# Start-up of the decoder layer: finer input loads, four-slot layernorm statistics computed two tiles at a time, and normalisation split between the Scalar and Vector engines

A Trainium2 kernel in raw Bass, reviewed for correctness before it was run.

## The reference

~~~python
import numpy as np
import jax
import jax.numpy as jnp
def _softmax(x, axis=-1):
    return jax.nn.softmax(x, axis=axis)
def _gelu(x):
    return jax.nn.gelu(x, approximate=True)
def _silu(x):
    return jax.nn.silu(x)
def _sigmoid(x):
    return jax.nn.sigmoid(x)
def _layernorm(x, axis=-1, eps=1e-05):
    m = jnp.mean(x, axis=axis, keepdims=True)
    v = jnp.var(x, axis=axis, keepdims=True)
    return (x - m) / jnp.sqrt(v + eps)
def _scatter_add(tgt, idx, src, axis=0):
    return tgt.at[idx].add(src)
def _segment_sum(src, seg, n):
    return jax.ops.segment_sum(src, seg, n)
kernel_name = 'mk_decoder_preln_d1_seqx_r4_7cb0f6'
def setup_inputs(seed: int=0):
    np.random.seed(seed)
    _w = jnp.asarray
    def _rec_inputs():
        import jax
        import jax.numpy as jnp
        _rk = jax.random.key(seed)
        x = -0.000125 + 0.9999 * jax.random.normal(jax.random.fold_in(_rk, 1), (2, 1024, 256), jnp.float32)
        _lenS = 1024 - jax.random.randint(jax.random.fold_in(_rk, 7), (2,), 0, max(1, 1024 // 4) + 1, jnp.int32)
        _lenS2 = 77 - jax.random.randint(jax.random.fold_in(_rk, 8), (2,), 0, max(1, 77 // 4) + 1, jnp.int32)
        _ctx_768P = jax.random.normal(jax.random.fold_in(_rk, 11), (2, 16, 192), jnp.float32)
        _ctx_768c = jax.random.dirichlet(jax.random.fold_in(_rk, 511), 0.3 * jnp.ones((16,), jnp.float32), (2, 77))
        _ctx_768t = jnp.einsum('bsk,bkd->bsd', _ctx_768c, _ctx_768P)
        _ctx_768t = _ctx_768t * jax.lax.rsqrt(jnp.mean(jnp.square(_ctx_768t)) + 1e-12) * 0.953939
        ctx_768 = 0.00272024 + 0.999456 * (_ctx_768t + 0.3 * jax.random.normal(jax.random.fold_in(_rk, 611), (2, 77, 192), jnp.float32))
        return (x, ctx_768)
    x, ctx_768 = _rec_inputs()
    def _L0_attn_setup():
        import jax, jax.numpy as jnp
        import numpy as np
        DIM = 256
        H = 16
        DH = DIM // H
        NF = 64
        EPS = 1e-06
        key = jax.random.key(seed)
        ks = jax.random.split(key, 10)
        B, L = (4, 1024)
        s = 1.0 / np.sqrt(DIM)
        x = jax.random.normal(ks[0], (B, L, DIM), dtype=jnp.float32)
        Wq = jax.random.normal(ks[1], (DIM, DIM), dtype=jnp.float32) * s
        Wk = jax.random.normal(ks[2], (DIM, DIM), dtype=jnp.float32) * s
        Wv = jax.random.normal(ks[3], (DIM, DIM), dtype=jnp.float32) * s
        Wo = jax.random.normal(ks[4], (DIM, DIM), dtype=jnp.float32) * s
        bq = jax.random.normal(ks[5], (DIM,), dtype=jnp.float32) * s
        bk = jax.random.normal(ks[6], (DIM,), dtype=jnp.float32) * s
        bv = jax.random.normal(ks[7], (DIM,), dtype=jnp.float32) * s
        bo = jax.random.normal(ks[8], (DIM,), dtype=jnp.float32) * s
        Wrf = jax.random.normal(ks[9], (1, H, DH, NF), dtype=jnp.float32)
        return {'x': x, 'Wq': Wq, 'bq': bq, 'Wk': Wk, 'bk': bk, 'Wv': Wv, 'bv': bv, 'Wo': Wo, 'bo': bo, 'Wrf': Wrf}
    _L0_attn_all = _L0_attn_setup()
    _L0_attn_in = {k: v for k, v in _L0_attn_all.items() if k in ('Wq', 'bq', 'Wk', 'bk', 'Wv', 'bv', 'Wo', 'bo', 'Wrf')}
    del _L0_attn_all
    def _L0_xattn_setup():
        import jax, jax.numpy as jnp
        import numpy as np
        N_HEADS = 8
        D_EMBED = 256
        D_CROSS = 192
        D_HEAD = D_EMBED // N_HEADS
        key = jax.random.key(seed)
        ks = jax.random.split(key, 10)
        B, SQ, SKV = (8, 1024, 77)
        scale_e = 1.0 / np.sqrt(D_EMBED)
        scale_c = 1.0 / np.sqrt(D_CROSS)
        return {'x': jax.random.normal(ks[0], (B, SQ, D_EMBED), dtype=jnp.float32), 'y': jax.random.normal(ks[1], (B, SKV, D_CROSS), dtype=jnp.float32), 'Wq': jax.random.normal(ks[2], (D_EMBED, D_EMBED), dtype=jnp.float32) * scale_e, 'bq': jnp.zeros((D_EMBED,), dtype=jnp.float32), 'Wk': jax.random.normal(ks[3], (D_CROSS, D_EMBED), dtype=jnp.float32) * scale_c, 'bk': jnp.zeros((D_EMBED,), dtype=jnp.float32), 'Wv': jax.random.normal(ks[4], (D_CROSS, D_EMBED), dtype=jnp.float32) * scale_c, 'bv': jnp.zeros((D_EMBED,), dtype=jnp.float32), 'Wo': jax.random.normal(ks[5], (D_EMBED, D_EMBED), dtype=jnp.float32) * scale_e, 'bo': jnp.zeros((D_EMBED,), dtype=jnp.float32)}
    _L0_xattn_all = _L0_xattn_setup()
    _L0_xattn_in = {k: v for k, v in _L0_xattn_all.items() if k in ('Wq', 'bq', 'Wk', 'bk', 'Wv', 'bv', 'Wo', 'bo')}
    del _L0_xattn_all
    def _L0_ffn_setup():
        import jax, jax.numpy as jnp
        import numpy as np
        B, N, DIM = (2, 512, 256)
        HEADS, DIM_HEAD, EXPERTS = (8, 64, 8)
        SCALE = DIM_HEAD ** (-0.5)
        key = jax.random.key(seed)
        ks = jax.random.split(key, 6)
        dim_inner = HEADS * DIM_HEAD
        return {'x': jax.random.normal(ks[0], (B, N, DIM), jnp.float32), 'w_q': jax.random.normal(ks[1], (DIM, dim_inner), jnp.float32) * 0.02, 'w_k': jax.random.normal(ks[2], (DIM, dim_inner), jnp.float32) * 0.02, 'w_gate': jax.random.normal(ks[3], (DIM, HEADS * EXPERTS), jnp.float32) * 0.02, 'value_experts': jax.random.normal(ks[4], (EXPERTS, HEADS, DIM, DIM_HEAD), jnp.float32) * 0.02, 'output_experts': jax.random.normal(ks[5], (EXPERTS, HEADS, DIM_HEAD, DIM), jnp.float32) * 0.02}
    _L0_ffn_all = _L0_ffn_setup()
    _L0_ffn_in = {k: v for k, v in _L0_ffn_all.items() if k in ('w_q', 'w_k', 'w_gate', 'value_experts', 'output_experts')}
    del _L0_ffn_all
    return {'x': x, 'ctx_768': ctx_768, 'L0_attn_Wq': _L0_attn_in['Wq'], 'L0_attn_bq': _L0_attn_in['bq'], 'L0_attn_Wk': _L0_attn_in['Wk'], 'L0_attn_bk': _L0_attn_in['bk'], 'L0_attn_Wv': _L0_attn_in['Wv'], 'L0_attn_bv': _L0_attn_in['bv'], 'L0_attn_Wo': _L0_attn_in['Wo'], 'L0_attn_bo': _L0_attn_in['bo'], 'L0_attn_Wrf': _L0_attn_in['Wrf'], 'L0_xattn_Wq': _L0_xattn_in['Wq'], 'L0_xattn_bq': _L0_xattn_in['bq'], 'L0_xattn_Wk': _L0_xattn_in['Wk'], 'L0_xattn_bk': _L0_xattn_in['bk'], 'L0_xattn_Wv': _L0_xattn_in['Wv'], 'L0_xattn_bv': _L0_xattn_in['bv'], 'L0_xattn_Wo': _L0_xattn_in['Wo'], 'L0_xattn_bo': _L0_xattn_in['bo'], 'L0_ffn_w_q': _L0_ffn_in['w_q'], 'L0_ffn_w_k': _L0_ffn_in['w_k'], 'L0_ffn_w_gate': _L0_ffn_in['w_gate'], 'L0_ffn_value_experts': _L0_ffn_in['value_experts'], 'L0_ffn_output_experts': _L0_ffn_in['output_experts']}
def reference(x, ctx_768, L0_attn_Wq, L0_attn_bq, L0_attn_Wk, L0_attn_bk, L0_attn_Wv, L0_attn_bv, L0_attn_Wo, L0_attn_bo, L0_attn_Wrf, L0_xattn_Wq, L0_xattn_bq, L0_xattn_Wk, L0_xattn_bk, L0_xattn_Wv, L0_xattn_bv, L0_xattn_Wo, L0_xattn_bo, L0_ffn_w_q, L0_ffn_w_k, L0_ffn_w_gate, L0_ffn_value_experts, L0_ffn_output_experts):
    import jax
    import jax.numpy as jnp
    def _L0_attn_ref(x, Wq, bq, Wk, bk, Wv, bv, Wo, bo, Wrf):
        import jax, jax.numpy as jnp
        import numpy as np
        DIM = 256
        H = 16
        DH = DIM // H
        NF = 64
        EPS = 1e-06
        B, L, _ = x.shape
        W0 = Wrf[0]
        def split_heads(y):
            return y.reshape(B, L, H, DH).transpose(0, 2, 1, 3)
        q = split_heads(x @ Wq.T + bq)
        k = split_heads(x @ Wk.T + bk)
        v = split_heads(x @ Wv.T + bv)
        logits = jnp.einsum('bhld,hdf->bhlf', k, W0) - 0.5 * jnp.sum(k * k, axis=-1, keepdims=True)
        alpha = jax.nn.softmax(logits.reshape(B, H, L * NF), axis=2)
        alpha = alpha.reshape(B, H, L, NF)
        N = jnp.einsum('bhlf,bhld->bhfd', alpha, v)
        D = jnp.sum(alpha, axis=2)
        phi = jax.nn.softmax(jnp.einsum('bhld,hdf->bhlf', q, W0), axis=-1)
        num = jnp.einsum('bhlf,bhfd->bhld', phi, N)
        den = jnp.einsum('bhlf,bhf->bhl', phi, D)
        out = num / (den[..., None] + EPS)
        ctx = out.transpose(0, 2, 1, 3).reshape(B, L, DIM)
        return ctx @ Wo.T + bo
    def _L0_xattn_ref(x, y, Wq, bq, Wk, bk, Wv, bv, Wo, bo):
        import jax, jax.numpy as jnp
        import numpy as np
        N_HEADS = 8
        D_EMBED = 256
        D_CROSS = 192
        D_HEAD = D_EMBED // N_HEADS
        B, SQ, _ = x.shape
        q = x @ Wq + bq
        k = y @ Wk + bk
        v = y @ Wv + bv
        q = q.reshape(B, SQ, N_HEADS, D_HEAD).transpose(0, 2, 1, 3)
        k = k.reshape(B, -1, N_HEADS, D_HEAD).transpose(0, 2, 1, 3)
        v = v.reshape(B, -1, N_HEADS, D_HEAD).transpose(0, 2, 1, 3)
        scale = 1.0 / jnp.sqrt(jnp.asarray(D_HEAD, dtype=q.dtype))
        weight = jnp.einsum('bhqd,bhkd->bhqk', q, k) * scale
        weight = jax.nn.softmax(weight, axis=-1)
        out = jnp.einsum('bhqk,bhkd->bhqd', weight, v)
        out = out.transpose(0, 2, 1, 3).reshape(B, SQ, D_EMBED)
        return out @ Wo + bo
    def _L0_ffn_ref(x, w_q, w_k, w_gate, value_experts, output_experts):
        import jax, jax.numpy as jnp
        import numpy as np
        B, N, DIM = (2, 512, 256)
        HEADS, DIM_HEAD, EXPERTS = (8, 64, 8)
        SCALE = DIM_HEAD ** (-0.5)
        b, n, _ = x.shape
        q = (x @ w_q).reshape(b, n, HEADS, DIM_HEAD).transpose(0, 2, 1, 3)
        k = (x @ w_k).reshape(b, n, HEADS, DIM_HEAD).transpose(0, 2, 1, 3)
        gates = jax.nn.sigmoid((x @ w_gate).reshape(b, n, HEADS, EXPERTS).transpose(0, 2, 1, 3))
        sel = jnp.argmax(gates, axis=-1)
        gm = jax.nn.one_hot(sel, EXPERTS, dtype=x.dtype) * gates
        values = jnp.einsum('bhne,ehdk,bnd->bhnk', gm, value_experts, x)
        sim = jnp.einsum('bhid,bhjd->bhij', q * SCALE, k)
        causal_mask = jnp.triu(jnp.ones((n, n), dtype=bool), 1)
        sim = jnp.where(causal_mask, jnp.finfo(sim.dtype).min, sim)
        attn = jax.nn.softmax(sim, axis=-1)
        out = jnp.einsum('bhij,bhjk->bhik', attn, values)
        out = jnp.einsum('bhne,ehkd,bhnk->bhnd', gm, output_experts, out)
        return out.sum(axis=1)
    x = x + _L0_attn_ref(_layernorm(x, axis=-1), L0_attn_Wq, L0_attn_bq, L0_attn_Wk, L0_attn_bk, L0_attn_Wv, L0_attn_bv, L0_attn_Wo, L0_attn_bo, L0_attn_Wrf)
    x = x + _L0_xattn_ref(_layernorm(x, axis=-1), ctx_768, L0_xattn_Wq, L0_xattn_bq, L0_xattn_Wk, L0_xattn_bk, L0_xattn_Wv, L0_xattn_bv, L0_xattn_Wo, L0_xattn_bo)
    x = x + _L0_ffn_ref(_layernorm(x, axis=-1), L0_ffn_w_q, L0_ffn_w_k, L0_ffn_w_gate, L0_ffn_value_experts, L0_ffn_output_experts)
    return x
_drawn_inputs = setup_inputs
def setup_inputs(seed=0):
    import zlib
    import numpy as np
    out = dict(_drawn_inputs(seed))
    spreads = {'L0_xattn_bq': (0.0, 0.368),
     'L0_xattn_bk': (0.0, 0.8),
     'L0_xattn_bv': (0.0, 0.1),
     'L0_xattn_bo': (0.0, 0.1)}
    factors = {'L0_ffn_w_q': 8.0,
     'L0_ffn_w_k': 8.0,
     'L0_ffn_w_gate': 5.841,
     'L0_ffn_value_experts': 5.367,
     'L0_ffn_output_experts': 5.423}
    for name, (base, spread) in spreads.items():
        noise = np.random.default_rng([zlib.crc32(name.encode()), seed]).standard_normal(out[name].shape)
        drawn = base * np.exp(spread * noise) if base else spread * noise
        out[name] = jnp.asarray(drawn.astype(out[name].dtype))
    for name, factor in factors.items():
        out[name] = (out[name] * factor).astype(out[name].dtype)
    return out
~~~

## The kernel before

This version passed the check below.

Parts that the change does not touch are left out, as marked.

~~~python
import concourse.bass as bass
from concourse import mybir
from contextlib import ExitStack
def decoder_layer(nc: bass.Bass, d, out: bass.AP):
    fp32 = mybir.dt.float32
    fp32r = mybir.dt.float32r
    bf16 = mybir.dt.bfloat16
    u32 = mybir.dt.uint32
    ALU = mybir.AluOpType
    ACT = mybir.ActivationFunctionType
    AX = mybir.AxisListType
    ACROSS_MAX = bass.bass_isa.ReduceOp.max
    P = 128
    B, S, D = d["x"].shape
    TT = S // P
    CH = 512
    NC = S // CH
    TC = CH // P
    DA = D // P
    HALF = P // 2
    H1, HD1, NF = 16, 16, 64
    V1W = HD1 + 1
    PAIRS1 = H1 // 2
    WIN = 3 * 2 * V1W
    EPS_LN = 1e-5
    H2, HD2 = 8, 32
    DCP, SKV = d["ctxT"].shape[0], d["ctxT"].shape[2] // B
# ... lines 28 to 38 left out
    HK = H3 * HD3
    G = H3 * E3
    BLOCKS = [(c, j) for c in range(NC) for j in range(TC * (c + 1))]
    NB = len(BLOCKS)
    NEP = E3 * PAIRS3
    RING = 4
    LAG = 2
    SLOTS = 2
    MASKS = 4
    SUMMED = [(0, 0), (0, 1), (0, 2), (1, 0), (0, 3), (1, 1), (1, 2), (1, 3)]
    SUMMED += [(e, p) for e in range(2, E3) for p in range(PAIRS3)]
    LAST_OF = {e: max(n for n, (x, _) in enumerate(SUMMED) if x == e) for e in range(E3)}
    GW = G + H3
    ctx = ExitStack()
    with ctx:
        def sb(name, shape, dt=fp32):
            return ctx.enter_context(nc.sbuf_tensor(name, shape, dt))
        X = sb("X", [P, B, TT, D])
        WkT, WqT, WvT, WoT = (sb(n, [P, DA, D]) for n in ("WkT", "WqT", "WvT", "WoT"))
        W0 = sb("W0", [P, DA, H1 // DA * NF])
        W2q, W2o = sb("W2q", [P, DA, D]), sb("W2o", [P, DA, D])
        Wg = sb("Wg", [P, DA, 96])
        expert = sb("expert", [P, 4 * D])
        expert_hi, expert_lo = (sb(n, [P, SLOTS, 4 * D], fp32r) for n in ("expert_hi", "expert_lo"))
        W3_hi, W3_lo = (sb(n, [P, 2, DA, HK], fp32r) for n in ("W3_hi", "W3_lo"))
        wide_hi, wide_lo = (sb(n, [P, DA, S], fp32r) for n in ("wide_hi", "wide_lo"))
        cols = sb("cols", [P, 8])
        rows = sb("rows", [P, 3, D])
        const = sb("const", [P, 2 * P + 96 + G + E3])
        ident = const[:, 0:P]
        eps_blk = const[:, P:2 * P]
        head_of = const[:, 2 * P:2 * P + 96]
        pick_f = const[:, 2 * P + 96:2 * P + 96 + G]
        iota_e = const[:, 2 * P + 96 + G:]
        ident_b = sb("ident_b", [P, P], bf16)
        neg = sb("neg", [P, 2, P], bf16)
        kblk = sb("kblk", [P, B, DA, 4 * SKV])
        vblk = sb("vblk", [P, B, K2C, WIDE2])
        xT = sb("xT", [P, DA, S])
        xn = sb("xn", [P, 2, D])
        st = sb("st", [P, 2, 6])
        mv = sb("mv", [P, 2, 2])
        ve = sb("ve", [P, 2, 1])
        minus_half = sb("minus_half", [P, 1])
        rstd = sb("rstd", [P, 2, 1])
        shift = sb("shift", [P, 2, 1])
        top = sb("top", [P, 2, H1])
        rc = sb("rc", [P, 2, H1])
        N1_at = lambda k: min(max(0, k - 1), PAIRS1 - 3) * 2 * V1W
        REGION = 15960
        region = sb("region", [P, REGION])
        at = [0]
        def view(words):
            v = region[:, at[0]:at[0] + words]
            at[0] += words
            assert at[0] <= REGION, at
            return v
        W2k = view(2 * D)[0:DCP].rearrange("p (i n) -> p i n", i=2)
        W2v = view(2 * D)[0:DCP].rearrange("p (i n) -> p i n", i=2)
        ctxT = view(2 * B * SKV)[0:DCP].rearrange("p (i n) -> p i n", i=2)
        v2 = expert[0:SKV, 0:B * H2 * V2W].rearrange("p (b h w) -> p b h w", b=B, h=H2)
        bv2 = view(D)
        neg_f = view(2 * P).rearrange("p (i s) -> p i s", i=2)
        at[0] = 0
        E1 = view(TT * H1 * NF).rearrange("p (t n) -> p t n", t=TT)
# ... lines 104 to 128 left out
        PT = view(RING * CH).rearrange("p (n s) -> p n s", n=RING)
# ... lines 130 to 140 left out
        rden = view(S)
        kst, kx, qq, qx = ([sb(f"{n}{i}", [P, S], fp32r) for i in range(2)]
                           for n in ("kst", "kx", "qq", "qx"))
        o_lo = lambda p: (wide_hi, wide_lo)[p // 2][:, p % 2, :]
        gb = sb("gb", [P, S])
        hot_T = gb[0:G, :].bitcast(bf16)[:, 0:S]
        gate_T = gb[G:GW, :]
        hot_rows = nc.dram_tensor("hot_rows", (B, G, S), bf16, kind="Internal").ap()
        gate_rows = nc.dram_tensor("gate_rows", (B, H3, S), fp32, kind="Internal").ap()
        halves_kept = nc.dram_tensor("halves_kept", (2 * E3, 2, P, 4 * D), fp32, kind="Internal").ap()
        ps = ctx.enter_context(nc.psum_tensor("ps", [P, 8, CH], fp32))
        PER = dict(
            var_ready=3 * TT, rstd_ready=3 * TT, shift_ready=3 * TT, ve_ready=3 * TT, xn_ready=3 * TT, xnT_ps=3 * TT, xT_ready=3 * TT, bias_added=2 * TT,
            k_ps=2 * NC, k_sb=2 * NC, q_ps=2 * NC, q_sb=2 * NC, v_ps=TT, v_sb=TT, kk_sb=1, kk_ps=1,
            fk_ps=TT, mk_ready=DA * TT, fk_sub=TT, e_ready=TT, ak_top_ready=1, k_max_ready=1, ak_ready=1, w_ready=1, wv_ready=1,
# ... lines 156 to 160 left out
            val_ps=TT * E3, val_a=TT, val_v=TT * (E3 - 1), v3_ready=TT + 1,
            qk_ps=PAIRS3 * 2 * NC, qk_sb=PAIRS3 * 2 * NC,
            qq_ready=2 * H3, kst_ready=2 * H3, qx_ready=H3, kx_ready=H3, o_sb=2 * H3 * NC, o_round=PAIRS3 * NC + 1, o_lo_ready=PAIRS3 * NC + 1,
            s_ps=H3 * NB, s_max=H3 * NB, tile_max=H3, mxT_ps=H3, m_row=H3,
            st_ps=H3 * NB, pt_ready=H3 * NB, av_used=H3 * NB, oT_ready=PAIRS3 * NC + 1,
            mo_hi_ready=NEP, mo_lo_ready=NEP,
            x_lo=TT, windows_clear=1, piece_hi=2 * E3, piece_lo=2 * E3, mo_used=NEP, out_ready=TC,
        )
        sem = {n: ctx.enter_context(nc.semaphore(n)) for n in PER}
        (const_in, cols_in, rows_in, kv_in, x_first, x_second, x_next, front_in, later_in, w3_in, expert_in,
         v2_placed, stored, cleared, blocks_clear, casts, w3_hi, w3_lo, c2k_ps, c2v_ps, c2k_sb, c2v_sb, dve_step) = (
            ctx.enter_context(nc.semaphore(n)) for n in (
                "const_in", "cols_in", "rows_in", "kv_in", "x_first", "x_second", "x_next", "front_in", "later_in",
                "w3_in", "expert_in", "v2_placed", "stored", "cleared", "blocks_clear", "casts", "w3_hi", "w3_lo",
                "c2k_ps", "c2v_ps", "c2k_sb", "c2v_sb", "dve_step"))
        rows_kept, gates_in = (ctx.enter_context(nc.semaphore(n)) for n in ("rows_kept", "gates_in"))
        mask_in = [ctx.enter_context(nc.semaphore(f"mask_in{i}")) for i in range(MASKS)]
        piece_kept, piece_in = ([ctx.enter_context(nc.semaphore(f"{n}{i}")) for i in range(SLOTS)]
                                for n in ("piece_kept", "piece_in"))
        block = ctx.enter_context(nc.Block())
        def until(eng, name, b, k):
            if b * PER[name] + k > 0:
                eng.wait_ge(sem[name], b * PER[name] + k)
        SETUP = 7
        LOADS_KV, LOADS_FRONT, LOADS_LATER = 5, 4, 4
        N1_RUNS = [(0, 1, 0), (1, PAIRS1 - 1, 2 * V1W), (PAIRS1 - 1, PAIRS1, 4 * V1W)]
        PIECES = 2 * E3
        V2_RUNS = [(h, max(h * SKV, c * P), min((h + 1) * SKV, (c + 1) * P), c)
                   for c in range(K2C) for h in range(FIRST2[c], FIRST2[c] + HEADS2[c])]
        SPLIT_AT = (3, 8)
        ROUND_AT = {(5, 4): 0, (5, 6): 1, (5, 8): 2, (5, 10): 3, (6, 6): 4, (7, 6): 5}
        PARTS = [(p, c * CH, (c + 1) * CH) for p in range(PAIRS3) for c in range(NC)]
        PARTS[-1:] = [(PAIRS3 - 1, CH, CH + CH // 2), (PAIRS3 - 1, CH + CH // 2, S)]
        STATS_AT = {3 * t + 2: t for t in range(TT)}
        APPLY_AT = {3 * t + 4: t for t in range(TT)}
        TURN_AT = {3 * t + 5: t for t in range(TT)}
        QUERIES_AT = {3: (0,), 4: (1,), 7: (2, 3)}
        OFFSET = (0, 10)
        VALUES_AT = OFFSET[1] + TT + 1
        LAST = VALUES_AT + TT
        GATES_AT, GATE_BANK = (VALUES_AT + 2, VALUES_AT + 5), (6, 5)
        SCORES = [(t, c) for t in range(TT) for c in range(t // TC + 1)]
        SCORES_AT = {3: (0, 1, 2), 4: (3, 4), 5: (5, 6), 6: (7, 8), 7: (9, 10), 8: (11,)}
        MAX_ROW_AT = 9
        PROJECT_AT = (3, 5, 7, 10)
        SUM_BANK = (3, 7)
        MAX_BANKS = 3
        max_bank = lambda h, m: ((4, 5, 7) if h == 0 else (0, 1, 2))[m % MAX_BANKS]
        PROJECT_FIRST, SCORES_FIRST = 4 * TT, 5 * TT + 4
        ENDS = [sum(TC * (k + 1) for k in range(c + 1)) for c in range(NC)]
        def row_bank(b, a, t):
            return 7 if a else 3 if b else 2 + t % 2
        def due(s, lag):
            return [(a, s - OFFSET[a] - lag) for a in range(2) if 0 <= s - OFFSET[a] - lag < TT]
        def piece_used(eng, b, q):
# ... lines 216 to 219 left out
        def piece_here(eng, b, q):
            if b == 0 and q < E3:
                until(eng, "piece_lo", 0, q + 1)
            else:
                eng.wait_ge(piece_in[q % SLOTS], 32 * ((b * PIECES + q - E3) // SLOTS + 1))
        @block.sync
        def _(sp):
            xv = d["x"].rearrange("b (t p) e -> b p t e", p=P)
            ov = out.rearrange("b (t p) e -> b p t e", p=P)
            sp.dma_start(X[:, 0, 0:TC, :], xv[0, :, 0:TC, :]).then_inc(x_first, 16)
            sp.dma_start(const[:, :], d["const"]).then_inc(const_in, 16)
            sp.dma_start(X[:, 0, TC:TT, :], xv[0, :, TC:TT, :]).then_inc(x_second, 16)
            sp.dma_start(rows[:, :, :], d["rows"]).then_inc(rows_in, 16)
            for w, n in ((W2k, "W2k"), (W2v, "W2v"), (ctxT, "ctxT"), (bv2, "bv2"), (neg_f, "neg_f")):
                sp.dma_start(w, d[n]).then_inc(kv_in, 16)
            sp.dma_start(cols[:, :], d["cols"]).then_inc(cols_in, 16)
            for w, n in ((WkT, "WkT"), (WqT, "WqT"), (WvT, "WvT"), (W0, "W0")):
                sp.dma_start(w[:, :, :], d[n]).then_inc(front_in, 16)
            for w, n in ((WoT, "WoT"), (W2q, "W2q"), (W2o, "W2o"), (Wg, "Wg")):
                sp.dma_start(w[:, :, :], d[n]).then_inc(later_in, 16)
            sp.dma_start(X[:, 1, :, :], xv[1]).then_inc(x_next, 16)
            sp.wait_ge(blocks_clear, 2)
            sp.wait_ge(c2v_sb, B)
            for bb in range(B):
                for h, r0, r1, c in V2_RUNS:
                    w0 = (h - FIRST2[c]) * V2W
                    sp.dma_start(vblk[r0 - c * P:r1 - c * P, bb, c, w0:w0 + V2W],
                                 v2[r0 - h * SKV:r1 - h * SKV, bb, h, :]).then_inc(v2_placed, 16)
            sp.wait_ge(v2_placed, 16 * B * len(V2_RUNS))
            sp.dma_start(expert[:, :], d["W3q"]).then_inc(w3_in, 16)
            sp.wait_ge(w3_lo, 1)
            sp.dma_start(expert[:, :], d["W3k"]).then_inc(w3_in, 16)
            sp.wait_ge(w3_lo, 2)
            def keep_rows(b):
# ... lines 254 to 260 left out
            def fetch_mask(b, n):
                e, p = SUMMED[n]
                for i in range(2):
                    row = (2 * p + i) * E3 + e
                    sp.dma_start(masks[i * HALF:(i + 1) * HALF, n % MASKS, :],
                                 hot_rows[b, row:row + 1, :].broadcast_to([HALF, S])
                                 ).then_inc(mask_in[n % MASKS], 16)
            for q in range(PIECES):
                until(sp, "piece_lo", 0, q)
                sp.dma_start(expert[:, :], d["value_experts" if q < E3 else "output_experts"][:, q % E3, :]
                             ).then_inc(expert_in, 16)
                if q == SLOTS:
                    keep_rows(0)
# ... lines 274 to 316 left out
        def _(pool):
            cleared_so_far = [0]
            def clear(what, value):
                pool.memset(what, value).then_inc(cleared, 1)
                cleared_so_far[0] += 1
                pool.wait_ge(cleared, cleared_so_far[0])
            clear(minus_half[:, :], -0.5)
            def piece_low(b, q):
                g = b * PIECES + q
                until(pool, "piece_hi", b, q + 1)
                pool.tensor_tensor(expert_lo[:, g % SLOTS, :], expert[:, :],
                                   expert_hi[:, g % SLOTS, :].bitcast(fp32), ALU.subtract
                                   ).then_inc(sem["piece_lo"], 1)
                until(pool, "piece_lo", b, q + 1)
            def queries_low(b, h):
                i, own = h % 2, HALF * (h % 2)
                until(pool, "qq_ready", b, 2 * h + 1)
                if h >= 2:
                    until(pool, "st_ps", b, (h - 1) * NB)
                pool.tensor_tensor(qx[i][own:own + HALF, :], raw[own:own + HALF, 0, :],
                                   qq[i][own:own + HALF, :].bitcast(fp32), ALU.subtract
                                   ).then_inc(sem["qx_ready"], 1)
                until(pool, "qx_ready", b, h + 1)
            for b in range(B):
                def rstd_of(b, a, t):
                    i, idx = t % 2, a * TT + t
                    until(pool, "var_ready", b, idx + 1)
                    if idx >= 2:
                        until(pool, "xn_ready", b, idx - 1)
                    pool.tensor_scalar(ve[:, i, :], mv[:, i, 1:2], EPS_LN, None, ALU.add
                                       ).then_inc(sem["ve_ready"], 1)
                    until(pool, "ve_ready", b, idx + 1)
                    pool.tensor_tensor(rstd[:, i, :], ve[:, i, :], minus_half[:, :],
                                       ALU.pow).then_inc(sem["rstd_ready"], 1)
                    until(pool, "rstd_ready", b, idx + 1)
                    pool.tensor_scalar(shift[:, i, :], mv[:, i, 0:1], rstd[:, i, 0:1], -1.0,
                                       ALU.mult, ALU.mult).then_inc(sem["shift_ready"], 1)
                    until(pool, "shift_ready", b, idx + 1)
                def add_bias(b, a, t):
                    until(pool, "xn_ready", b, a * TT + t + 1)
                    if b + a + t == 0:
                        pool.wait_ge(rows_in, 16)
                    pool.tensor_tensor(X[:, b, t, :], X[:, b, t, :], rows[:, 1 + a, :],
                                       ALU.add).then_inc(sem["bias_added"], 1)
                    until(pool, "bias_added", b, a * TT + t + 1)
                def norm_step(b, a, s):
                    if s < TT:
                        rstd_of(b, a, s)
                    if s and a < 2:
                        add_bias(b, a, s - 1)
                if b == 0:
                    for t in range(TT):
                        rstd_of(b, 0, t)
                    for t in range(TT):
                        add_bias(b, 0, t)
                    for i in range(2):
                        oth = HALF * (1 - i)
                        clear(qx[i][oth:oth + HALF, :].bitcast(fp32), 0.0)
                        clear(kx[i][oth:oth + HALF, :].bitcast(fp32), 0.0)
                        clear(kx[i][oth:oth + TT, :].bitcast(fp32), 1.0)
                until(pool, "oT_ready", b, 0)
                pool.memset(N1w, 0.0).then_inc(sem["windows_clear"], 1)
                until(pool, "windows_clear", b, 1)
                if b == 0:
                    for i in range(2):
                        pool.wait_ge(w3_hi, i + 1)
                        pool.tensor_tensor(W3_lo[:, i].rearrange("p a n -> p (a n)"), expert[:, :],
                                           W3_hi[:, i].rearrange("p a n -> p (a n)").bitcast(fp32), ALU.subtract
                                           ).then_inc(w3_lo, 1)
                        pool.wait_ge(w3_lo, i + 1)
# ... lines 387 to 401 left out
                for t in range(TT):
                    until(pool, "val_v", b, TT * (E3 - 2) + t + 1)
                    pool.tensor_tensor(V3_heads[:, t], V3_heads[:, t],
                                       gtop[:, t, :].rearrange("p (a i) -> p a i", i=2).unsqueeze(3)
                                       .broadcast_to([P, PAIRS3, 2, HD3]), ALU.mult).then_inc(sem["v3_ready"], 1)
                    until(pool, "v3_ready", b, t + 2)
                def outputs_low(k):
                    p, c0, c1 = PARTS[k]
                    until(pool, "o_round", b, k + 1)
                    pool.tensor_tensor(o_lo(p)[:, c0:c1], oT[:, p, c0:c1], o_lo(p)[:, c0:c1].bitcast(fp32),
                                       ALU.subtract).then_inc(sem["o_lo_ready"], 1)
                    until(pool, "o_lo_ready", b, k + 1)
                for h in range(H3):
# ... lines 415 to 425 left out
                    if b + 1 < B and n in STATS_AT:
                        norm_step(b + 1, 0, STATS_AT[n])
                    if b + 1 < B and n == max(APPLY_AT):
                        norm_step(b + 1, 0, TT)
        @block.scalar
        def _(act):
            def copy(dst, src, name):
                act.activation(dst, src, ACT.Copy).then_inc(sem[name], 1)
            def norm_apply(b, a, t):
                i, idx = t % 2, a * TT + t
                until(act, "shift_ready", b, idx + 1)
                if idx >= 2:
                    until(act, "xnT_ps", b, idx - 1)
                act.activation(xn[:, i, :], X[:, b, t, :], ACT.Identity, bias=shift[:, i, 0:1],
                               scale=rstd[:, i, 0:1]).then_inc(sem["xn_ready"], 1)
            def norm_evac(b, a, t):
                until(act, "xnT_ps", b, a * TT + t + 1)
                if a == 2:
                    act.activation(wide_hi[:, :, t * P:(t + 1) * P],
                                   ps[:, 7, 0:D].rearrange("p (a s) -> p a s", a=DA), ACT.Copy)
                copy(xT[:, :, t * P:(t + 1) * P],
                     ps[:, row_bank(b, a, t), 0:D].rearrange("p (a s) -> p a s", a=DA), "xT_ready")
            def biased(dst, n, bank, col, ready, name, b):
                c, half = n // 2, n % 2
                until(act, ready, b, n + 1)
                act.activation(dst[:, half, c * CH:(c + 1) * CH], ps[:, bank + n % 2, :], ACT.Identity,
                               bias=cols[:, col + half:col + half + 1]).then_inc(sem[name], 1)
            def piece_high(b, q):
                g = b * PIECES + q
                act.wait_ge(expert_in, 16 * (g + 1))
                if SLOTS <= q < E3 + SLOTS:
                    piece_used(act, b, q - SLOTS)
                if q >= SLOTS:
                    act.wait_ge(piece_kept[q % SLOTS], 32 * (q // SLOTS))
                copy(expert_hi[:, g % SLOTS, :], expert[:, :], "piece_hi")
            for t in range(TT):
                norm_apply(0, 0, t)
                if t:
                    norm_evac(0, 0, t - 1)
            norm_evac(0, 0, TT - 1)
            act.wait_ge(cols_in, 16)
            act.wait_ge(blocks_clear, 2)
            act.wait_ge(c2k_ps, 1)
            for bb in range(B):
                for a in range(DA):
                    for h in range(4):
                        r = HD2 * h
                        last = act.activation(kblk[r:r + HD2, bb, a, h * SKV:(h + 1) * SKV],
                                              ps[r:r + HD2, a, bb * SKV:(bb + 1) * SKV], ACT.Identity,
                                              bias=cols[r:r + HD2, 6 + a:7 + a])
                last.then_inc(c2k_sb, 1)
            for b in range(B):
                for n in range(2 * NC):
# ... lines 479 to 481 left out
                for t in range(TT):
# ... lines 483 to 486 left out
                    if b == 0 and t in (1, 4):
                        i = t // 4
                        act.wait_ge(w3_in, 16 * (i + 1))
                        act.activation(W3_hi[:, i].rearrange("p a n -> p (a n)"), expert[:, :], ACT.Copy
                                       ).then_inc(w3_hi, 1)
# ... lines 492 to 611 left out
                for n in range(NEP):
                    if b + 1 < B and n in APPLY_AT:
                        norm_apply(b + 1, 0, APPLY_AT[n])
                    if b + 1 < B and n in TURN_AT:
                        norm_evac(b + 1, 0, TURN_AT[n])
        @block.vector
        def _(dve):
            steps = [0]
            def step(ins):
                steps[0] += 1
                ins.then_inc(dve_step, 1)
                dve.wait_ge(dve_step, steps[0])
            def norm_stats(b, a, t):
                i, idx = t % 2, a * TT + t
                step(dve.bn_stats(st[:, i, :], X[:, b, t, :]))
                if idx >= 2:
                    until(dve, "shift_ready", b, idx - 1)
                dve.bn_aggr(mv[:, i, :], st[:, i, :]).then_inc(sem["var_ready"], 1)
            dve.memset(kblk[:, :, :, :], 0.0).then_inc(blocks_clear, 1)
            dve.memset(vblk[:, :, :, :], 0.0).then_inc(blocks_clear, 1)
            dve.wait_ge(x_first, 16)
            for t in range(TT):
                if t == TC:
                    dve.wait_ge(x_second, 16)
                norm_stats(0, 0, t)
            dve.wait_ge(const_in, 16)
            dve.wait_ge(kv_in, 16 * LOADS_KV)
            dve.tensor_copy(ident_b[:, :], ident).then_inc(casts, 1)
            dve.tensor_copy(neg[:, :, :], neg_f).then_inc(casts, 1)
            step(dve.memset(v2[:, :, :, HD2:V2W], 1.0))
            for bb in range(B):
                dve.wait_ge(c2v_ps, bb + 1)
                dve.tensor_tensor(v2[:, bb, :, 0:HD2],
                                  ps[0:SKV, 6 + bb, 0:D].rearrange("p (h k) -> p h k", h=H2),
                                  bv2[0:SKV].rearrange("p (h k) -> p h k", h=H2),
                                  ALU.add).then_inc(c2v_sb, 1)
            for b in range(B):
                step(dve.memset(V1_all, 1.0))
                for t in range(TT):
                    f = ps[:, 2 - 2 * (t % 2):4 - 2 * (t % 2), :].rearrange("p g (a h f) -> p a g h f", a=DA, f=NF)
# ... lines 652 to 656 left out
                    for a in range(DA):
                        until(dve, "mk_ready", b, t * DA + a + 1)
                        last = dve.tensor_tensor(e4[:, a], f[:, a],
                                                 m4[:, a].unsqueeze(3).broadcast_to([P, 2, H1 // 4, NF]),
                                                 ALU.subtract)
                    last.then_inc(sem["fk_sub"], 1)
                    until(dve, "v_ps", b, t + 1)
                    dve.tensor_tensor(V1[:, t, :, 0:HD1],
                                      ps[:, 4 + t % 2, 0:D].rearrange("p (h k) -> p h k", h=H1),
                                      rows[:, 0, :].rearrange("p (h k) -> p h k", h=H1),
                                      ALU.add).then_inc(sem["v_sb"], 1)
                until(dve, "kk_ps", b, 1)
                step(dve.scalar_tensor_tensor(ak_all, ps[:, 6, 0:TT * H1], -0.5, mk_all, ALU.mult, ALU.add))
                dve.tensor_reduce(ak_top, ak.rearrange("p t h -> p h t"), AX.X, ALU.max
                                  ).then_inc(sem["ak_top_ready"], 1)
                def gates(c):
                    ts = slice(c * TC, (c + 1) * TC)
                    g3f = g3[:, ts].rearrange("p t h e -> p (t h e)")
                    g3c, gwc, onec, hotc, gt, gi = (v[:, ts] for v in (g3, gw, one, hot, gtop, gidx))
                    each = lambda v: v.unsqueeze(3).broadcast_to([P, TC, H3, E3])
                    until(dve, "gate_exp", b, c + 1)
                    step(dve.tensor_scalar(g3f, g3f, 1.0, None, ALU.add))
                    step(dve.reciprocal(g3f, g3f))
                    step(dve.tensor_reduce(gt, g3c, AX.X, ALU.max))
                    step(dve.tensor_tensor(onec, g3c, each(gt), ALU.is_equal))
                    step(dve.scalar_tensor_tensor(gwc.rearrange("p t h e -> p (t h) e"),
                                                  onec.rearrange("p t h e -> p (t h) e"), -float(E3),
                                                  iota_e.unsqueeze(1).broadcast_to([P, TC * H3, E3]),
                                                  ALU.mult, ALU.add))
                    step(dve.tensor_reduce(gi, gwc, AX.X, ALU.min))
                    dve.tensor_tensor(hotc, gwc, each(gi), ALU.is_equal).then_inc(sem["g_ready"], 1)
                until(dve, "k_max_ready", b, 1)
                dve.tensor_tensor(ak, ak, k_max.unsqueeze(1).broadcast_to([P, TT, H1]),
                                  ALU.subtract).then_inc(sem["ak_ready"], 1)
                until(dve, "w_ready", b, 1)
                dve.tensor_tensor(V1.rearrange("p t h w -> p (t h) w"), V1.rearrange("p t h w -> p (t h) w"),
                                  ak_all.unsqueeze(2).broadcast_to([P, TT * H1, V1W]),
                                  ALU.mult).then_inc(sem["wv_ready"], 1)
                for s in range(LAST):
                    if s - 2 in GATES_AT:
                        gates(GATES_AT.index(s - 2))
                    for a, t in due(s, 0):
                        i = t % 2
                        H = (H1, H2)[a]
                        until(dve, "f_ps", b, a * TT + t + 1)
                        F = (NF, SKV)[a]
# ... lines 703 to 715 left out
                    if s == 2:
# ... lines 717 to 725 left out
                        for k0, k1, w0 in N1_RUNS:
                            dens = N1w[:, k0:k1, w0 + HD1:w0 + 2 * V1W:V1W]
                            dve.tensor_tensor(dens, dens, ps[:, 6, 2 * k0:2 * k1].rearrange("p (a i) -> p a i", i=2),
                                              ALU.add).then_inc(sem["n_ready"], 1)
                    for a, t in due(s, 2):
                        i = t % 2
                        H, HD, W = (H1, HD1, V1W) if a == 0 else (H2, HD2, V2W)
# ... lines 733 to 737 left out
                        dve.tensor_tensor(cx[:, i, :].rearrange("p (h k) -> p h k", h=H), num[:, :, 0:HD],
                                          rc[:, i, 0:H].unsqueeze(2).broadcast_to([P, H, HD]),
                                          ALU.mult).then_inc(sem["cx_ready"], 1)
                    for a, t in due(s, 7):
                        if a:
                            cs = slice(t * P, (t + 1) * P)
                            until(dve, "xT_ready", b, 2 * TT + t + 1)
                            dve.tensor_tensor(wide_lo[:, :, cs], xT[:, :, cs], wide_hi[:, :, cs].bitcast(fp32),
                                              ALU.subtract).then_inc(sem["x_lo"], 1)
                    for a, t in due(s, 4):
                        until(dve, "y_ps", b, a * TT + t + 1)
# ... lines 749 to 774 left out
                def max_row(h):
# ... lines 776 to 779 left out
                    dve.scalar_tensor_tensor(qx[i][oth:oth + TT, :].rearrange("p (t s) -> p t s", t=TT),
                                             ps[0:TT, 6, 0:P].unsqueeze(1).broadcast_to([TT, TT, P]), -1.0,
                                             ident[0:TT, 0:TT].unsqueeze(2).broadcast_to([TT, TT, P]),
                                             ALU.mult, ALU.mult).then_inc(sem["m_row"], 1)
                def inverted(k, c0, c1):
                    until(dve, "o_sb", b, 2 * (NC * (2 * PARTS[k][0] + 1) + c0 // CH + 1))
# ... lines 786 to 837 left out
                for n in range(NEP):
# ... lines 839 to 843 left out
                    if b + 1 < B and n in STATS_AT:
                        if n == min(STATS_AT):
                            dve.wait_ge(x_next, 16)
                        norm_stats(b + 1, 0, STATS_AT[n])
                for i in range(TC):
                    if i == 0:
                        until(dve, "mo_used", b, NEP)
                    dve.tensor_tensor(X[:, b, 2 * i:2 * i + 2, :],
                                      ps[:, 4 + i, :].rearrange("p (t n) -> p t n", t=2),
                                      X[:, b, 2 * i:2 * i + 2, :], ALU.add).then_inc(sem["out_ready"], 1)
        @block.tensor
        def _(pe):
            mm = pe.matmul
            def norm_transpose(b, a, t):
                idx = a * TT + t
                until(pe, "xn_ready", b, idx + 1)
                until(pe, "xT_ready", b, idx if b + a else idx - 1)
                for h in range(DA):
                    last = pe.transpose(ps[:, row_bank(b, a, t), h * P:(h + 1) * P],
                                        xn[:, t % 2, h * P:(h + 1) * P], ident)
                last.then_inc(sem["xnT_ps"], 1)
            def values(b, n):
                e, t = n // TT, n % TT
# ... lines 867 to 873 left out
                elif n >= 4 + TT:
                    until(pe, "val_v", b, n - 3 - TT)
                rows_of, columns = slice(t * P, (t + 1) * P), lambda w, i: w[:, g % SLOTS, i * HK:(i + 1) * HK]
                parts = [(x, w, i) for i in range(DA)
                         for x, w in ((wide_hi, expert_hi), (wide_hi, expert_lo), (wide_lo, expert_hi))]
# ... lines 879 to 888 left out
            def cross_keys_values():
                pe.wait_ge(kv_in, 16 * LOADS_KV)
                for a in range(DA):
                    for i in range(2):
                        last = mm(ps[:, a, 0:B * SKV], W2k[:, i, a * P:(a + 1) * P], ctxT[:, i, :],
                                  start=(i == 0), stop=(i == 1))
                last.then_inc(c2k_ps, 1)
                for bb in range(B):
                    for i in range(2):
                        last = mm(ps[0:SKV, 6 + bb, 0:D], ctxT[:, i, bb * SKV:(bb + 1) * SKV], W2v[:, i, :],
                                  start=(i == 0), stop=(i == 1))
                    last.then_inc(c2v_ps, 1)
            pe.wait_ge(const_in, 16)
            for t in range(TT):
                norm_transpose(0, 0, t)
            cross_keys_values()
            pe.wait_ge(front_in, 16 * LOADS_FRONT)
            for b in range(B):
                until(pe, "xT_ready", b, TT)
                for n in range(2 * NC):
                    if n >= 2:
                        until(pe, "k_sb", b, n - 1)
                    projection(n, 2, WkT, "k_ps")
                until(pe, "k_sb", b, 2 * NC)
                pe.wait_ge(c2k_sb, B)
                pe.wait_ge(c2v_sb, B)
                if b:
                    until(pe, "out_ready", b - 1, TC)
                for t in range(TT):
                    if t == 1:
                        until(pe, "kk_sb", b, 1)
                        for m in range(TT * DA):
                            last = mm(ps[:, 6, m * 8:m * 8 + 96], kk[:, m % DA, m // DA * P:(m // DA + 1) * P],
                                      head_of, start=(m == 0), stop=(m == TT * DA - 1), skip_group_check=True)
                        last.then_inc(sem["kk_ps"], 1)
                    if t >= 2:
                        until(pe, "fk_sub", b, t - 1)
                    for a in range(DA):
                        for g in range(2):
                            r, wide = slice(g * HALF, (g + 1) * HALF), CH // 2
                            last = mm(ps[:, 2 - 2 * (t % 2) + g, a * wide:(a + 1) * wide],
                                      kqT[r, a, t * P:(t + 1) * P], W0[r, a, g * wide:(g + 1) * wide],
                                      start=True, stop=True)
                    last.then_inc(sem["fk_ps"], 1)
                    if t >= 2:
                        until(pe, "v_sb", b, t - 1)
                    for i in range(DA):
                        last = mm(ps[:, 4 + t % 2, 0:D], xT[:, i, t * P:(t + 1) * P], WvT[:, i, :],
                                  start=(i == 0), stop=(i == DA - 1))
                    last.then_inc(sem["v_ps"], 1)
                    for n in QUERIES_AT.get(t, ()):
                        until(pe, "q_sb", b, n)
                        projection(n, 7 - n % 2, WqT, "q_ps")
                until(pe, "fk_sub", b, TT - 1)
                if b == 0:
                    pe.wait_ge(later_in, 16 * LOADS_LATER)
                def gates(c):
                    until(pe, "xT_ready", b, 2 * TT + (c + 1) * TC)
                    until(pe, "cx_ready", b, 2 * TT)
                    if c:
                        until(pe, "var_ready", b, 3 * TT)
                    for t in range(TC):
                        for i in range(DA):
# ... lines 952 to 1159 left out
def kernel(x, ctx_768, L0_attn_Wq, L0_attn_bq, L0_attn_Wk, L0_attn_bk, L0_attn_Wv, L0_attn_bv, L0_attn_Wo,
# ... lines 1161 to 1166 left out
    P = 128
# ... lines 1168 to 1172 left out
    B, S, D = x.shape
    DC = c.shape[2]
# ... lines 1175 to 1181 left out
    E, H, _, K = ve.shape
# ... lines 1183 to 1187 left out
    TT = S // P
    const = np.concatenate([
        np.eye(P), np.where(r // NF == k // NF, 1e-6, 0.0),
        (r // HD1 == np.arange(96)[None, :]), (r % (H * E) == np.arange(H * E)[None, :]),
        np.tile(np.arange(E)[None, :], (P, 1))], axis=1).astype(f)
# ... lines 1193 to 1213 left out
    for name, a in data.items():
        a = np.ascontiguousarray(a)
        arrays[f"in_{name}"] = a
        d[name] = nc.dram_tensor(f"in_{name}", a.shape, mybir.dt.from_np(a.dtype), kind="ExternalInput").ap()
    out = nc.dram_tensor("out_0", (B, S, D), mybir.dt.from_np(x.dtype), kind="ExternalOutput").ap()
# ... lines 1219 to 1222 left out
~~~

## The change

The change shortens the time before the first projections of batch 0. The x load is cut into four pieces with one semaphore each, and the weight loads are reordered and split by first consumer. The layernorm statistics get four slots instead of two, and GpSimd computes the first layernorm's rstd and shift for two tiles per instruction. The Vector engine normalises the last three tiles, and the cross-attention key and value projections move between the two halves of the transposes to fill TensorE's wait.

~~~diff
--- before.py
+++ after.py
@@ -76,13 +76,13 @@
         vblk = sb("vblk", [P, B, K2C, WIDE2])
         xT = sb("xT", [P, DA, S])
         xn = sb("xn", [P, 2, D])
         st = sb("st", [P, 2, 6])
-        mv = sb("mv", [P, 2, 2])
-        ve = sb("ve", [P, 2, 1])
+        mv = sb("mv", [P, 4, 2])
+        ve = sb("ve", [P, 4, 1])
         minus_half = sb("minus_half", [P, 1])
-        rstd = sb("rstd", [P, 2, 1])
-        shift = sb("shift", [P, 2, 1])
+        rstd = sb("rstd", [P, 4, 1])
+        shift = sb("shift", [P, 4, 1])
         top = sb("top", [P, 2, H1])
         rc = sb("rc", [P, 2, H1])
         N1_at = lambda k: min(max(0, k - 1), PAIRS1 - 3) * 2 * V1W
         REGION = 15960
@@ -166,24 +166,25 @@
             mo_hi_ready=NEP, mo_lo_ready=NEP,
             x_lo=TT, windows_clear=1, piece_hi=2 * E3, piece_lo=2 * E3, mo_used=NEP, out_ready=TC,
         )
         sem = {n: ctx.enter_context(nc.semaphore(n)) for n in PER}
-        (const_in, cols_in, rows_in, kv_in, x_first, x_second, x_next, front_in, later_in, w3_in, expert_in,
+        (const_in, cols_in, rows_in, kv_in, side_in, wk_in, shift_made, x_next, front_in, later_in, w3_in, expert_in,
          v2_placed, stored, cleared, blocks_clear, casts, w3_hi, w3_lo, c2k_ps, c2v_ps, c2k_sb, c2v_sb, dve_step) = (
             ctx.enter_context(nc.semaphore(n)) for n in (
-                "const_in", "cols_in", "rows_in", "kv_in", "x_first", "x_second", "x_next", "front_in", "later_in",
+                "const_in", "cols_in", "rows_in", "kv_in", "side_in", "wk_in", "shift_made", "x_next", "front_in", "later_in",
                 "w3_in", "expert_in", "v2_placed", "stored", "cleared", "blocks_clear", "casts", "w3_hi", "w3_lo",
                 "c2k_ps", "c2v_ps", "c2k_sb", "c2v_sb", "dve_step"))
         rows_kept, gates_in = (ctx.enter_context(nc.semaphore(n)) for n in ("rows_kept", "gates_in"))
+        x_in = [ctx.enter_context(nc.semaphore(f"x_in{i}")) for i in range(TT // 2)]
         mask_in = [ctx.enter_context(nc.semaphore(f"mask_in{i}")) for i in range(MASKS)]
         piece_kept, piece_in = ([ctx.enter_context(nc.semaphore(f"{n}{i}")) for i in range(SLOTS)]
                                 for n in ("piece_kept", "piece_in"))
         block = ctx.enter_context(nc.Block())
         def until(eng, name, b, k):
             if b * PER[name] + k > 0:
                 eng.wait_ge(sem[name], b * PER[name] + k)
         SETUP = 7
-        LOADS_KV, LOADS_FRONT, LOADS_LATER = 5, 4, 4
+        LOADS_KV, LOADS_SIDE, LOADS_FRONT, LOADS_LATER = 3, 2, 3, 4
         N1_RUNS = [(0, 1, 0), (1, PAIRS1 - 1, 2 * V1W), (PAIRS1 - 1, PAIRS1, 4 * V1W)]
         PIECES = 2 * E3
         V2_RUNS = [(h, max(h * SKV, c * P), min((h + 1) * SKV, (c + 1) * P), c)
                    for c in range(K2C) for h in range(FIRST2[c], FIRST2[c] + HEADS2[c])]
@@ -202,8 +203,9 @@
         SCORES = [(t, c) for t in range(TT) for c in range(t // TC + 1)]
         SCORES_AT = {3: (0, 1, 2), 4: (3, 4), 5: (5, 6), 6: (7, 8), 7: (9, 10), 8: (11,)}
         MAX_ROW_AT = 9
         PROJECT_AT = (3, 5, 7, 10)
+        BY_SCALAR = 5
         SUM_BANK = (3, 7)
         MAX_BANKS = 3
         max_bank = lambda h, m: ((4, 5, 7) if h == 0 else (0, 1, 2))[m % MAX_BANKS]
         PROJECT_FIRST, SCORES_FIRST = 4 * TT, 5 * TT + 4
@@ -225,16 +227,20 @@
         @block.sync
         def _(sp):
             xv = d["x"].rearrange("b (t p) e -> b p t e", p=P)
             ov = out.rearrange("b (t p) e -> b p t e", p=P)
-            sp.dma_start(X[:, 0, 0:TC, :], xv[0, :, 0:TC, :]).then_inc(x_first, 16)
-            sp.dma_start(const[:, :], d["const"]).then_inc(const_in, 16)
-            sp.dma_start(X[:, 0, TC:TT, :], xv[0, :, TC:TT, :]).then_inc(x_second, 16)
+            for i in range(TT // 2):
+                sp.dma_start(X[:, 0, 2 * i:2 * i + 2, :], xv[0, :, 2 * i:2 * i + 2, :]).then_inc(x_in[i], 16)
+                if i == 0:
+                    sp.dma_start(const[:, :], d["const"]).then_inc(const_in, 16)
+            for w, n in ((W2k, "W2k"), (W2v, "W2v"), (ctxT, "ctxT")):
+                sp.dma_start(w, d[n]).then_inc(kv_in, 16)
+            sp.dma_start(WkT[:, :, :], d["WkT"]).then_inc(wk_in, 16)
+            sp.dma_start(cols[:, :], d["cols"]).then_inc(cols_in, 16)
+            for w, n in ((bv2, "bv2"), (neg_f, "neg_f")):
+                sp.dma_start(w, d[n]).then_inc(side_in, 16)
             sp.dma_start(rows[:, :, :], d["rows"]).then_inc(rows_in, 16)
-            for w, n in ((W2k, "W2k"), (W2v, "W2v"), (ctxT, "ctxT"), (bv2, "bv2"), (neg_f, "neg_f")):
-                sp.dma_start(w, d[n]).then_inc(kv_in, 16)
-            sp.dma_start(cols[:, :], d["cols"]).then_inc(cols_in, 16)
-            for w, n in ((WkT, "WkT"), (WqT, "WqT"), (WvT, "WvT"), (W0, "W0")):
+            for w, n in ((W0, "W0"), (WvT, "WvT"), (WqT, "WqT")):
                 sp.dma_start(w[:, :, :], d[n]).then_inc(front_in, 16)
             for w, n in ((WoT, "WoT"), (W2q, "W2q"), (W2o, "W2o"), (Wg, "Wg")):
                 sp.dma_start(w[:, :, :], d[n]).then_inc(later_in, 16)
             sp.dma_start(X[:, 1, :, :], xv[1]).then_inc(x_next, 16)
@@ -338,12 +344,12 @@
                                    ).then_inc(sem["qx_ready"], 1)
                 until(pool, "qx_ready", b, h + 1)
             for b in range(B):
                 def rstd_of(b, a, t):
-                    i, idx = t % 2, a * TT + t
+                    i, idx = t % 4, a * TT + t
                     until(pool, "var_ready", b, idx + 1)
-                    if idx >= 2:
-                        until(pool, "xn_ready", b, idx - 1)
+                    if idx >= 4:
+                        until(pool, "xn_ready", b, idx - 3)
                     pool.tensor_scalar(ve[:, i, :], mv[:, i, 1:2], EPS_LN, None, ALU.add
                                        ).then_inc(sem["ve_ready"], 1)
                     until(pool, "ve_ready", b, idx + 1)
                     pool.tensor_tensor(rstd[:, i, :], ve[:, i, :], minus_half[:, :],
@@ -363,11 +369,28 @@
                     if s < TT:
                         rstd_of(b, a, s)
                     if s and a < 2:
                         add_bias(b, a, s - 1)
+                def rstd_of_two(t):
+                    two = slice(t % 4, t % 4 + 2)
+                    until(pool, "var_ready", 0, t + 2)
+                    if t >= 4:
+                        until(pool, "xn_ready", 0, t - 2)
+                    pool.tensor_scalar(ve[:, two, 0], mv[:, two, 1], EPS_LN, None, ALU.add
+                                       ).then_inc(sem["ve_ready"], 2)
+                    until(pool, "ve_ready", 0, t + 2)
+                    pool.tensor_tensor(rstd[:, two, 0], ve[:, two, 0], minus_half.broadcast_to([P, 2]),
+                                       ALU.pow).then_inc(sem["rstd_ready"], 2)
+                    until(pool, "rstd_ready", 0, t + 2)
+                    pool.tensor_tensor(shift[:, two, 0], mv[:, two, 0], rstd[:, two, 0], ALU.mult
+                                       ).then_inc(shift_made, 1)
+                    pool.wait_ge(shift_made, t // 2 + 1)
+                    pool.tensor_scalar(shift[:, two, 0], shift[:, two, 0], -1.0, None, ALU.mult
+                                       ).then_inc(sem["shift_ready"], 2)
+                    until(pool, "shift_ready", 0, t + 2)
                 if b == 0:
-                    for t in range(TT):
-                        rstd_of(b, 0, t)
+                    for t in range(0, TT, 2):
+                        rstd_of_two(t)
                     for t in range(TT):
                         add_bias(b, 0, t)
                     for i in range(2):
                         oth = HALF * (1 - i)
@@ -431,13 +454,13 @@
         def _(act):
             def copy(dst, src, name):
                 act.activation(dst, src, ACT.Copy).then_inc(sem[name], 1)
             def norm_apply(b, a, t):
-                i, idx = t % 2, a * TT + t
+                i, idx = t % 4, a * TT + t
                 until(act, "shift_ready", b, idx + 1)
                 if idx >= 2:
                     until(act, "xnT_ps", b, idx - 1)
-                act.activation(xn[:, i, :], X[:, b, t, :], ACT.Identity, bias=shift[:, i, 0:1],
+                act.activation(xn[:, t % 2, :], X[:, b, t, :], ACT.Identity, bias=shift[:, i, 0:1],
                                scale=rstd[:, i, 0:1]).then_inc(sem["xn_ready"], 1)
             def norm_evac(b, a, t):
                 until(act, "xnT_ps", b, a * TT + t + 1)
                 if a == 2:
@@ -458,9 +481,10 @@
                 if q >= SLOTS:
                     act.wait_ge(piece_kept[q % SLOTS], 32 * (q // SLOTS))
                 copy(expert_hi[:, g % SLOTS, :], expert[:, :], "piece_hi")
             for t in range(TT):
-                norm_apply(0, 0, t)
+                if t < BY_SCALAR:
+                    norm_apply(0, 0, t)
                 if t:
                     norm_evac(0, 0, t - 1)
             norm_evac(0, 0, TT - 1)
             act.wait_ge(cols_in, 16)
@@ -621,22 +645,27 @@
                 steps[0] += 1
                 ins.then_inc(dve_step, 1)
                 dve.wait_ge(dve_step, steps[0])
             def norm_stats(b, a, t):
-                i, idx = t % 2, a * TT + t
-                step(dve.bn_stats(st[:, i, :], X[:, b, t, :]))
-                if idx >= 2:
-                    until(dve, "shift_ready", b, idx - 1)
-                dve.bn_aggr(mv[:, i, :], st[:, i, :]).then_inc(sem["var_ready"], 1)
+                i, idx = t % 4, a * TT + t
+                step(dve.bn_stats(st[:, t % 2, :], X[:, b, t, :]))
+                if idx >= 4:
+                    until(dve, "shift_ready", b, idx - 3)
+                dve.bn_aggr(mv[:, i, :], st[:, t % 2, :]).then_inc(sem["var_ready"], 1)
             dve.memset(kblk[:, :, :, :], 0.0).then_inc(blocks_clear, 1)
             dve.memset(vblk[:, :, :, :], 0.0).then_inc(blocks_clear, 1)
-            dve.wait_ge(x_first, 16)
             for t in range(TT):
-                if t == TC:
-                    dve.wait_ge(x_second, 16)
+                if t % 2 == 0:
+                    dve.wait_ge(x_in[t // 2], 16)
                 norm_stats(0, 0, t)
+            for t in range(BY_SCALAR, TT):
+                until(dve, "shift_ready", 0, t + 1)
+                until(dve, "xn_ready", 0, t)
+                until(dve, "xnT_ps", 0, t - 1)
+                dve.tensor_scalar(xn[:, t % 2, :], X[:, 0, t, :], mv[:, t % 4, 0:1], rstd[:, t % 4, 0:1],
+                                  ALU.subtract, ALU.mult).then_inc(sem["xn_ready"], 1)
             dve.wait_ge(const_in, 16)
-            dve.wait_ge(kv_in, 16 * LOADS_KV)
+            dve.wait_ge(side_in, 16 * LOADS_SIDE)
             dve.tensor_copy(ident_b[:, :], ident).then_inc(casts, 1)
             dve.tensor_copy(neg[:, :, :], neg_f).then_inc(casts, 1)
             step(dve.memset(v2[:, :, :, HD2:V2W], 1.0))
             for bb in range(B):
@@ -898,21 +927,25 @@
                         last = mm(ps[0:SKV, 6 + bb, 0:D], ctxT[:, i, bb * SKV:(bb + 1) * SKV], W2v[:, i, :],
                                   start=(i == 0), stop=(i == 1))
                     last.then_inc(c2v_ps, 1)
             pe.wait_ge(const_in, 16)
-            for t in range(TT):
+            for t in range(TC):
                 norm_transpose(0, 0, t)
             cross_keys_values()
-            pe.wait_ge(front_in, 16 * LOADS_FRONT)
+            for t in range(TC, TT):
+                norm_transpose(0, 0, t)
+            pe.wait_ge(wk_in, 16)
             for b in range(B):
                 until(pe, "xT_ready", b, TT)
                 for n in range(2 * NC):
                     if n >= 2:
                         until(pe, "k_sb", b, n - 1)
                     projection(n, 2, WkT, "k_ps")
                 until(pe, "k_sb", b, 2 * NC)
-                pe.wait_ge(c2k_sb, B)
-                pe.wait_ge(c2v_sb, B)
+                if b == 0:
+                    pe.wait_ge(c2k_sb, B)
+                    pe.wait_ge(c2v_sb, B)
+                    pe.wait_ge(front_in, 16 * LOADS_FRONT)
                 if b:
                     until(pe, "out_ready", b - 1, TC)
                 for t in range(TT):
                     if t == 1:
~~~

## The check

The check is the build for the chip, then a run in the instruction-level simulator with its race detector on. The run must end, and the outputs must be finite and agree with the reference within bounds. The ways it can end:

A. it passes
B. a data race: two accesses to the same memory (SBUF, PSUM or DRAM) that nothing orders, a PSUM bank conflict among them
C. a semaphore race: a wait that different increments can meet, or an increment or clear that is not ordered with a wait and can change what the wait sees
D. deadlock or hang: instructions wait on each other for ever, whether the build finds the cycle, the simulator stops, or the run times out
E. NaN or inf turns up in an output or on the way
F. wrong values: finite, but they differ from the reference by more than the check allows
G. a read of memory that was never written or still holds another tile's data, or an access out of bounds
H. the build refuses the kernel: no space, an operand or instruction that the hardware rules do not allow, or a check of the builder such as low-precision accumulation
I. the chip stops the program with an error

## The review, before the run

TT = 8, TC = 4, B = 2, BY_SCALAR = 5.

**`xn_ready`, now raised by two engines.** ACT raises it for tiles 0–4 and DVE for tiles 5–7. DVE's `until(dve, "xn_ready", 0, t)` puts its sixth increment after ACT's fifth. ACT's ninth comes after `norm_evac(0, 0, 7)`, which waits for `xnT_ps` 8, and PE raised that only after `xn_ready` 8. The increments are totally ordered, so each value names one tile.

**`xn` slots.** Tile t reuses the slot of t-2. DVE waits for `xnT_ps` t-1, which is the transpose of t-2. ACT keeps its old wait.

**Four-slot `rstd`/`shift`.** In `rstd_of_two(4)` slots 0 and 1 were read for tiles 0 and 1, and the wait is `xn_ready` 2. At t = 6 the wait is 4. Later, `rstd_of` at idx 9 waits for 6, which is the DVE read of tile 5. All match.

**`mv`.** `bn_aggr` at idx 4 waits for `shift_ready` 1, and the pair raises it to 2 after both GpSimd reads. DVE reads slots 1–3 for tiles 5–7. They are next written at idx 9–11, later in DVE's order and behind step-waited DVE instructions.

**`st`.** It still alternates on t % 2. The step-waited `bn_stats` of the tile between stands between a read and its overwrite, as before.

**Counts.** Four pairs raise `ve_ready`, `rstd_ready` and `shift_ready` by 2 each. That gives 8 for the first norm and 24 per batch, matching `PER`. `shift_made` reaches 1 to 4, as waited.

**Progress.** DVE's eight statistics need at most `shift_ready` 4, which needs only `var_ready` 4. Pair (4,5) needs `xn_ready` 2 and pair (6,7) needs 4, both from ACT. ACT's tile 4 needs `xnT_ps` 3. `cross_keys_values` waits only for `kv_in`, so its place before transposes 4–7 closes no cycle. DVE tile 7 needs `xnT_ps` 6. Transpose 5 needs `xT_ready` 4, which ACT gives in its t = 4 trip.

**PSUM.** Transposes use banks 2 and 3; cross keys use 0 and 1; cross values use 6 and 7. DVE can evacuate the cross values while the last transposes run. PE reuses 0, 1, 6 and 7 only after `c2k_sb` and `c2v_sb`. Making those waits `b == 0` loses nothing, since PE has already passed them.

**Loads.** `kv_in` is 3 × 16 for W2k, W2v and ctxT, all that PE reads there. `side_in` is 2 × 16 for bv2 and neg_f, which DVE reads. `wk_in` precedes the key projections. `front_in` at 48 precedes every use of W0, WvT and WqT. DVE's read of `rows[:, 0, :]` shows no direct `rows_in` wait, before or after. If queue order covered it, `rows` is still issued ahead of the three `front_in` loads that gate `v_ps`.

**Region overlay.** E1 covers the W2k to neg_f area. DVE writes it only after `c2v_ps` 2 and its own reads.

**X.** `add_bias` waits for `xn_ready` t+1, which covers the DVE reader too.

**Numerics.** (x − mean)·rstd on DVE equals ACT's x·rstd + shift up to rounding.

**Space.** The four tensors grow by 40 bytes per partition. The visible allocations total about 212,500 bytes of about 208 KiB (the Trainium skill's SBUF page: 224 KiB less 16 KiB scratch). That is tight but fits, and padding may absorb the growth.

**Least trusted place.** `minus_half.broadcast_to([P, 2])` is called on the tensor itself, whereas visible code slices into a view first. If the handle lacks that method, the build stops. The shape is otherwise legal: a size-1 dimension repeated with step 0, as other operands do. `then_inc(..., 2)` on compute instructions is also new in the visible code, though nothing shown clearly makes the builder refuse it.

Chances: A 0.80, B 0.04, C 0.02, D 0.02, E 0.005, F 0.01, G 0.005, H 0.095, I 0.005.

Forecast: A

## The result

The version passed the check. It also gave the right result on a Trainium2 chip.

## Which parts matter

Each of these was run through the same check:

- the change without its part at lines 367 to 435 (from `if b == 0:`) of the kernel before: failed with a data race ("RaceCondition: Single-core race (core 0) / WRITE(rstd) without proper synchronization with prior op READ(rstd) which is Activation instruction #4, but this WRITE is only synchronized with Activation instructions through #1. / Prior Instruction I-1200 : ACT Activation wait:S[xnT_ps]>=1 out=[dt.float32@xn_set:[[512, 128], [1, 256]]] in=[dt.float32@X_set+512:[[4096, 128], [1, 256]], dt.float32@shift_set:[[4, 128], [1, 1]], dt.float32@rstd_set:[[4, 128], [1, 1]], 0] func=ActivationFunctionType.Identity  update:S[xn_ready]++1")

## Why

The main risk is a slot of `rstd` or `shift` rewritten while a reader still needs it. Writer and reader must agree on two things: the slot index, and how far back the release wait reaches.

**The writer.** `rstd_of_two(4)` rewrites slots 0 and 1 after `until(pool, "xn_ready", 0, t - 2)`, which is 2, so tiles 0 and 1 have been normalised. `rstd_of_two(6)` waits for 4, which covers tiles 2 and 3. The single-tile `rstd_of` waits for `idx - 3`, the count that the tile four places back raises.

**The reader.** `norm_apply` uses `i, idx = t % 4, a * TT + t`. The run with a part left out decides this place. That part covers the pair function with its loop, and this index line, so the reader kept `t % 2` while `rstd_of` kept `t % 4` and `idx - 3`.

In the reported read, `wait:S[xnT_ps]>=1` means idx - 1 = 1. `X_set+512` is 2 × 256 elements, so it is tile 2. `rstd_set` carries no offset, so it is slot 0. Counting ACT's instructions as apply 0, apply 1, evacuate 0, apply 2, tile 2 is number 4, as reported.

The message does not name the writer's tile. Tile 4 fits: it rewrites slot 0 after `xn_ready` 1, which is instruction 1. With `t % 4`, tile 2 reads slot 2, and slot 0's last reader before that write is tile 0. The mismatched index would also have given tile 2 the statistics in slot 0.

**A similar slip.** Waiting for `t - 3` in the pair function would let tile 1's slot be rewritten before its read. Not run.

**Two engines raise `xn_ready`.** DVE's `until(dve, "xn_ready", 0, t)` puts increments 6 to 8 in order behind ACT's five. ACT's ninth follows `norm_evac(0, 0, 7)`, whose transpose waited for `xn_ready` 8. Without DVE's wait, an increment could stand for the wrong tile. Not run.

**`xn` slots.** DVE waits for `xnT_ps` t - 1, so tile t - 2 has been transposed before its slot is overwritten.

**Counts.** Four pairs raise `ve_ready`, `rstd_ready` and `shift_ready` by 2 each, which gives the 8 that eight single steps gave. A step of 1 would stop GpSimd at its own first wait for 2. Not run.

**Batch boundary.** In batch 1, idx 0 to 3 have no `xn_ready` wait, where only 0 and 1 had none before. GpSimd's earlier `until(pool, "val_v", ...)` covers this. The expert values need the transposed third norm of every tile, and so every earlier read of `rstd` and `shift`. Part of that chain is in lines left out.

**TensorE order.** `cross_keys_values` waits only for `kv_in`, three loads of 16. Its banks 0, 1, 6 and 7 are apart from transpose banks 2 and 3. The key projections wait for `wk_in`. W0, WvT and WqT wait for `front_in` at 48.

**Not settled.** The one partial run removed the pair arithmetic and the reader's index together, and its message explains only the index. The pair arithmetic alone, the DVE normalisation, the load order and the moved cross projections were not left out separately. For these only the complete change was run.

## On a chip

A simulator pass leaves open how DMA completions fall on real hardware: the Trainium skill's page on DMA says completion is not first-in-first-out per issuing engine, so the reordered loads depend on semaphores and not on queue order alone. This version was reported right on a Trainium2 chip, but how many runs that covers is not shown.

## The review in hindsight

The forecast was right. The deciding step was the four-slot paragraph, "In `rstd_of_two(4)` slots 0 and 1 were read for tiles 0 and 1, and the wait is `xn_ready` 2", with the later check at idx 9. The place it trusted least, `minus_half.broadcast_to([P, 2])`, was accepted by the build.

There are three real gaps. The paragraph checked the writer's waits but never stated the reader's index, `i, idx = t % 4` in `norm_apply`, though the partial run shows a race on `rstd` when that line keeps the old modulus.

It also did not look at batch 1, where idx 0 to 3 now start without an `xn_ready` wait. As far as the printed lines show, the order there comes through `val_v`, not through the slot waits.

Its remark on `rows`, "If queue order covered it", leans on issue order, which the DMA page does not accept as completion order. The wait may be in lines left out, and the detector raised nothing there.

## What to carry to other kernels

When a ring of slots is deepened, change the index in every writer and every reader, and the distance of each release wait, together. The partial run shows that one reader left on the old modulus turns a correct wait into a race, because the wait releases a slot that a later tile still reads. List each slot's readers by tile number and compare the last one with the count the writer waits for.
